# Quantised-input transposes moved to the gate/up PSUM tile and into the front phase, with the last down projection and the Pool work re-ordered around them

A Trainium2 kernel in raw Bass, reviewed for correctness before it was run.

## The reference

~~~python
import numpy as np
import jax
import jax.numpy as jnp
def _softmax(x, axis=-1):
    return jax.nn.softmax(x, axis=axis)
def _gelu(x):
    return jax.nn.gelu(x, approximate=True)
def _silu(x):
    return jax.nn.silu(x)
def _sigmoid(x):
    return jax.nn.sigmoid(x)
def _layernorm(x, axis=-1, eps=1e-05):
    m = jnp.mean(x, axis=axis, keepdims=True)
    v = jnp.var(x, axis=axis, keepdims=True)
    return (x - m) / jnp.sqrt(v + eps)
def _scatter_add(tgt, idx, src, axis=0):
    return tgt.at[idx].add(src)
def _segment_sum(src, seg, n):
    return jax.ops.segment_sum(src, seg, n)
kernel_name = 'mk_prb_d1_jaxref_r4_9f1a00'
def setup_inputs(seed: int=0):
    np.random.seed(seed)
    _w = jnp.asarray
    def _L0_attn_setup():
        import jax, jax.numpy as jnp
        import numpy as np
        B, T, C = (8, 512, 256)
        HS = 64
        H = C // HS
        LORA_R = 32
        TD_R = 64
        def _wkv6(r, k, v, w, u):
            n = r.shape[-1]
            decay = jnp.exp(-jnp.exp(w))
            def per_head(rt, kt, vt, dt, uh):
                def step(S, inp):
                    ri, ki, vi, di = inp
                    kv = ki[:, None] * vi[None, :]
                    y = ri @ (S + uh[:, None] * kv)
                    S = di[:, None] * S + kv
                    return (S, y)
                S0 = jnp.zeros((n, n), rt.dtype)
                _, ys = jax.lax.scan(step, S0, (rt, kt, vt, dt))
                return ys
            f = jax.vmap(per_head, in_axes=(0, 0, 0, 0, 0))
            f = jax.vmap(f, in_axes=(0, 0, 0, 0, None))
            return f(r, k, v, decay, u)
        key = jax.random.key(seed)
        ks = jax.random.split(key, 20)
        inp = {'x': jax.random.normal(ks[0], (B, T, C), jnp.float32), 'miu_x': jax.random.uniform(ks[1], (1, 1, C), jnp.float32), 'lambda_': jax.random.uniform(ks[2], (5, 1, 1, C), jnp.float32), 'A_lora': jax.random.normal(ks[3], (C, LORA_R * 5), jnp.float32) * 0.01, 'B_lora': jax.random.normal(ks[4], (5, LORA_R, C), jnp.float32) * 0.01, 'td_miu': -6.0 + 5.0 * jax.random.uniform(ks[5], (1, 1, C), jnp.float32), 'td_A': jax.random.normal(ks[6], (C, TD_R), jnp.float32) * 0.01, 'td_B': jax.random.normal(ks[7], (TD_R, C), jnp.float32) * 0.01, 'u': jax.random.normal(ks[8], (H, HS), jnp.float32) * 0.1, 'Wr': jax.random.normal(ks[9], (C, C), jnp.float32) * 0.02, 'Wk': jax.random.normal(ks[10], (C, C), jnp.float32) * 0.02, 'Wv': jax.random.normal(ks[11], (C, C), jnp.float32) * 0.02, 'Wg': jax.random.normal(ks[12], (C, C), jnp.float32) * 0.02, 'Wo': jax.random.normal(ks[13], (C, C), jnp.float32) * 0.02, 'gn_gamma': jnp.ones((C,), jnp.float32), 'gn_beta': jnp.zeros((C,), jnp.float32)}
        return inp
    _L0_attn_in = _L0_attn_setup()
    def _L0_ffn_setup():
        import jax, jax.numpy as jnp
        import numpy as np
        BLOCK = 16
        _GRID = jnp.array([0.0, 0.5, 1.0, 1.5, 2.0, 3.0, 4.0, 6.0], dtype=jnp.float32)
        _MID = jnp.array([0.25, 0.75, 1.25, 1.75, 2.5, 3.5, 5.0], dtype=jnp.float32)
        def fp4_quant_dequant(x):
            shape = x.shape
            xb = x.reshape(shape[:-1] + (shape[-1] // BLOCK, BLOCK))
            scale = jnp.max(jnp.abs(xb), axis=-1, keepdims=True) / 6.0
            scale = jnp.maximum(scale, jnp.float32(1e-12))
            xn = xb / scale
            idx = jnp.searchsorted(_MID, jnp.abs(xn))
            q = _GRID[idx] * jnp.sign(xn) * scale
            return q.reshape(shape)
        def fp4_linear(x, w):
            xq = fp4_quant_dequant(x)
            wq = fp4_quant_dequant(w)
            return jnp.einsum('bsk,nk->bsn', xq, wq)
        key = jax.random.key(seed)
        k1, k2, k3, k4 = jax.random.split(key, 4)
        H, I = (256, 704)
        x = jax.random.normal(k1, (4, 1024, H), dtype=jnp.float32)
        w_gate = jax.random.normal(k2, (I, H), dtype=jnp.float32) * 0.02
        w_up = jax.random.normal(k3, (I, H), dtype=jnp.float32) * 0.02
        w_down = jax.random.normal(k4, (H, I), dtype=jnp.float32) * 0.02
        return {'x': x, 'w_gate': w_gate, 'w_up': w_up, 'w_down': w_down}
    _L0_ffn_in = _L0_ffn_setup()
    _d = {'L0_attn_x': _L0_attn_in['x'], 'L0_attn_miu_x': _L0_attn_in['miu_x'], 'L0_attn_lambda_': _L0_attn_in['lambda_'], 'L0_attn_A_lora': _L0_attn_in['A_lora'], 'L0_attn_B_lora': _L0_attn_in['B_lora'], 'L0_attn_td_miu': _L0_attn_in['td_miu'], 'L0_attn_td_A': _L0_attn_in['td_A'], 'L0_attn_td_B': _L0_attn_in['td_B'], 'L0_attn_u': _L0_attn_in['u'], 'L0_attn_Wr': _L0_attn_in['Wr'], 'L0_attn_Wk': _L0_attn_in['Wk'], 'L0_attn_Wv': _L0_attn_in['Wv'], 'L0_attn_Wg': _L0_attn_in['Wg'], 'L0_attn_Wo': _L0_attn_in['Wo'], 'L0_attn_gn_gamma': _L0_attn_in['gn_gamma'], 'L0_attn_gn_beta': _L0_attn_in['gn_beta'], 'L0_ffn_w_gate': _L0_ffn_in['w_gate'], 'L0_ffn_w_up': _L0_ffn_in['w_up'], 'L0_ffn_w_down': _L0_ffn_in['w_down']}
    _x0 = _d['L0_attn_x']
    _d['L0_attn_x'] = jax.random.normal(jax.random.fold_in(jax.random.key(seed), 1), (4, 1024, 256), dtype=_x0.dtype)
    del _x0
    return _d
def reference(L0_attn_x, L0_attn_miu_x, L0_attn_lambda_, L0_attn_A_lora, L0_attn_B_lora, L0_attn_td_miu, L0_attn_td_A, L0_attn_td_B, L0_attn_u, L0_attn_Wr, L0_attn_Wk, L0_attn_Wv, L0_attn_Wg, L0_attn_Wo, L0_attn_gn_gamma, L0_attn_gn_beta, L0_ffn_w_gate, L0_ffn_w_up, L0_ffn_w_down):
    def _L0_attn_ref(x, miu_x, lambda_, A_lora, B_lora, td_miu, td_A, td_B, u, Wr, Wk, Wv, Wg, Wo, gn_gamma, gn_beta):
        import jax, jax.numpy as jnp
        import numpy as np
        B, T, C = (8, 512, 256)
        HS = 64
        H = C // HS
        LORA_R = 32
        TD_R = 64
        def _wkv6(r, k, v, w, u):
            n = r.shape[-1]
            decay = jnp.exp(-jnp.exp(w))
            def per_head(rt, kt, vt, dt, uh):
                def step(S, inp):
                    ri, ki, vi, di = inp
                    kv = ki[:, None] * vi[None, :]
                    y = ri @ (S + uh[:, None] * kv)
                    S = di[:, None] * S + kv
                    return (S, y)
                S0 = jnp.zeros((n, n), rt.dtype)
                _, ys = jax.lax.scan(step, S0, (rt, kt, vt, dt))
                return ys
            f = jax.vmap(per_head, in_axes=(0, 0, 0, 0, 0))
            f = jax.vmap(f, in_axes=(0, 0, 0, 0, None))
            return f(r, k, v, decay, u)
        b, t, c = x.shape
        h, n = u.shape
        x_last = jnp.pad(x, ((0, 0), (1, 0), (0, 0)))[:, :t]
        dxa = x_last - x
        xm = x + dxa * miu_x
        lora_h = jnp.tanh(xm @ A_lora).reshape(b, t, 5, -1)
        miu = lambda_ + jnp.einsum('btfi,fic->fbtc', lora_h, B_lora)
        xx = x[None] + dxa[None] * miu
        w_in, k_in, v_in, r_in, g_in = xx
        k = k_in @ Wk.T
        v = v_in @ Wv.T
        r = r_in @ Wr.T
        g = jax.nn.silu(g_in @ Wg.T)
        w = td_miu + jnp.tanh(w_in @ td_A) @ td_B
        def to_heads(z):
            return z.reshape(b, t, h, n).transpose(0, 2, 1, 3)
        y = _wkv6(to_heads(r), to_heads(k), to_heads(v), to_heads(w), u)
        y = y.transpose(0, 2, 1, 3)
        eps = 1e-05 * h
        mean = y.mean(-1, keepdims=True)
        var = y.var(-1, keepdims=True)
        yn = (y - mean) * jax.lax.rsqrt(var + eps)
        yn = yn * gn_gamma.reshape(h, n) + gn_beta.reshape(h, n)
        yn = yn.reshape(b, t, c)
        return yn * g @ Wo.T
    def _L0_ffn_ref(x, w_gate, w_up, w_down):
        import jax, jax.numpy as jnp
        import numpy as np
        BLOCK = 16
        _GRID = jnp.array([0.0, 0.5, 1.0, 1.5, 2.0, 3.0, 4.0, 6.0], dtype=jnp.float32)
        _MID = jnp.array([0.25, 0.75, 1.25, 1.75, 2.5, 3.5, 5.0], dtype=jnp.float32)
        def fp4_quant_dequant(x):
            shape = x.shape
            xb = x.reshape(shape[:-1] + (shape[-1] // BLOCK, BLOCK))
            scale = jnp.max(jnp.abs(xb), axis=-1, keepdims=True) / 6.0
            scale = jnp.maximum(scale, jnp.float32(1e-12))
            xn = xb / scale
            idx = jnp.searchsorted(_MID, jnp.abs(xn))
            q = _GRID[idx] * jnp.sign(xn) * scale
            return q.reshape(shape)
        def fp4_linear(x, w):
            xq = fp4_quant_dequant(x)
            wq = fp4_quant_dequant(w)
            return jnp.einsum('bsk,nk->bsn', xq, wq)
        gate = fp4_linear(x, w_gate)
        y = fp4_linear(x, w_up)
        h = jax.nn.silu(gate) * y
        return fp4_linear(h, w_down)
    x = L0_attn_x
    xn = _layernorm(x, axis=-1)
    x = x + _L0_attn_ref(xn, L0_attn_miu_x, L0_attn_lambda_, L0_attn_A_lora, L0_attn_B_lora, L0_attn_td_miu, L0_attn_td_A, L0_attn_td_B, L0_attn_u, L0_attn_Wr, L0_attn_Wk, L0_attn_Wv, L0_attn_Wg, L0_attn_Wo, L0_attn_gn_gamma, L0_attn_gn_beta) + _L0_ffn_ref(xn, L0_ffn_w_gate, L0_ffn_w_up, L0_ffn_w_down)
    return x
_drawn_inputs = setup_inputs
def setup_inputs(seed=0):
    import zlib
    import numpy as np
    out = dict(_drawn_inputs(seed))
    spreads = {'L0_attn_gn_gamma': (1.0, 0.6), 'L0_attn_gn_beta': (0.0, 0.8)}
    factors = {'L0_attn_miu_x': 8.0,
     'L0_attn_A_lora': 8.0,
     'L0_attn_B_lora': 8.0,
     'L0_attn_td_A': 64.0,
     'L0_attn_td_B': 64.0,
     'L0_attn_u': 48.205}
    for name, (base, spread) in spreads.items():
        noise = np.random.default_rng([zlib.crc32(name.encode()), seed]).standard_normal(out[name].shape)
        drawn = base * np.exp(spread * noise) if base else spread * noise
        out[name] = jnp.asarray(drawn.astype(out[name].dtype))
    for name, factor in factors.items():
        out[name] = (out[name] * factor).astype(out[name].dtype)
    return out
~~~

## The kernel before

This version passed the check below.

Parts that the change does not touch are left out, as marked.

~~~python
from contextlib import ExitStack
import concourse.bass as bass
from concourse import mybir
F32 = mybir.dt.float32
I32 = mybir.dt.int32
U32 = mybir.dt.uint32
ALU = mybir.AluOpType
ACT = mybir.ActivationFunctionType
AX = mybir.AxisListType
P = 128
B, T, C = 4, 1024, 256
L = 128
CHUNKS = T // L
HALVES = C // P
HS = 64
H = C // HS
UNITS = B * H
N = B * L
R_LORA, TD_R, MIXES = 32, 64, 5
I = 704
BLOCK = 16
HI = I // 2
NB = HI // BLOCK
MASKED = 5
KT = -(-I // P)
REST = I - (KT - 1) * P
PIECE = I
PIECES = 3 * C * I // P // PIECE
GU_TILES = 2 * I // P
LEVELS = [1 << n for n in range(7)]
W_MIX, K_MIX, V_MIX, R_MIX, G_MIX = range(MIXES)
LN_EPS = 1e-5
GN_EPS = 1e-5 * H
MAGIC = 1.5 * 2.0 ** 22
BELOW = 1.0 - 2.0 ** -24
EXPONENT = 0x7F800000
MIU_X, LAMBDA, TD_MIU, U_BONUS, GAMMA, BETA = 0, 2, 12, 14, 16, 18
VECS = 20
HBS = HALVES * B
DT_AT = {m: 2 * HBS * L - 2 * HBS * L // m for m in LEVELS + [L]}
MASK_AT = {m: L - L // m for m in LEVELS}
# ... lines 42 to 64 left out
def build(nc, x, vecs, w_lora, b_lora, td_a, td_b, w_proj, w_gu, w_dn, ident, masks, head_ones, out):
    with ExitStack() as ctx:
        def sb(name, shape, dt=F32):
            return ctx.enter_context(nc.sbuf_tensor(name, shape, dt))
# ... lines 69 to 123 left out
        pair = [ctx.enter_context(nc.psum_tensor(f"pair{n}", [P, 1024], F32)) for n in range(2)]
        ft = ctx.enter_context(nc.psum_tensor("ft", [P, 1024], F32))
        gu = ctx.enter_context(nc.psum_tensor("gu", [P, 1024], F32))
        dn = ft[:, 768:1024]
        def sem(name):
            return ctx.enter_context(nc.semaphore(name))
# ... lines 130 to 134 left out
        s_gu, s_trh, s_dn, s_wt = sem("s_gu"), sem("s_trh"), sem("s_dn"), sem("s_wt")
        s_res, s_xnt, s_lh, s_xqt, s_tdh, s_dec = sem("s_res"), sem("s_xnt"), sem("s_lh"), sem("s_xqt"), sem("s_tdh"), sem("s_dec")
        s_k, s_v, s_r, s_g, s_ktok, s_z0 = sem("s_k"), sem("s_v"), sem("s_r"), sem("s_g"), sem("s_ktok"), sem("s_z0")
        s_sg, s_hxt, s_wev, s_keep = sem("s_sg"), sem("s_hxt"), sem("s_wev"), sem("s_keep")
        s_init, s_lnvar, s_xn, s_xm, s_mix, s_tree = sem("s_init"), sem("s_lnvar"), sem("s_xn"), sem("s_xm"), sem("s_mix"), sem("s_tree")
        s_bon, s_rup, s_msk, s_y, s_gnvar, s_state = sem("s_bon"), sem("s_rup"), sem("s_msk"), sem("s_y"), sem("s_gnvar"), sem("s_state")
        s_z, s_xqn, s_att, s_hm, s_hqn, s_fo, s_wq = sem("s_z"), sem("s_xqn"), sem("s_att"), sem("s_hm"), sem("s_hqn"), sem("s_fo"), sem("s_wq")
        s_clear, s_pinit, s_dx, s_xx, s_rk, s_kup, s_vb = sem("s_clear"), sem("s_pinit"), sem("s_dx"), sem("s_xx"), sem("s_rk"), sem("s_kup"), sem("s_vb")
        s_lnr, s_yn, s_xq, s_hx, s_wsc = sem("s_lnr"), sem("s_yn"), sem("s_xq"), sem("s_hx"), sem("s_wsc")
# ... lines 144 to 147 left out
        CONST_LOADS = 11
# ... lines 149 to 157 left out
        def _(sp):
# ... lines 159 to 163 left out
            def store(step):
                sp.wait_ge(s_att, through(step))
                sp.wait_ge(s_fo, through(step, 4))
                sp.dma_start(out_v[step], ot[:]).then_inc(s_store, 16)
            load(0)
            sp.wait_ge(s_clear, 1)
            sp.dma_start(vec[:], vecs).then_inc(s_const, 16)
            sp.dma_start(ident_sb[:], ident).then_inc(s_const, 16)
            sp.dma_start(walora[:, :, 0:MIXES * R_LORA], w_lora.rearrange("(h p) c -> p h c", p=P)).then_inc(s_const, 16)
            for f in range(4):
# ... lines 174 to 191 left out
        @block.tensor
        def _(pe):
            def head_transposes(step):
                pe.wait_ge(s_xn, through(step))
                for h in range(HALVES):
                    for b in range(B):
                        at = h * N + b * L
                        t = pe.transpose(pair[1][:, at:at + L], xn[:, b, h * P:(h + 1) * P], ident_sb[:])
                t.then_inc(s_txn, 1)
            def head_transposes_q(step):
                pe.wait_ge(s_xq, through(step))
                if later(step):
                    pe.wait_ge(s_fo, before(step, 4))
                for h in range(HALVES):
                    for b in range(B):
                        at = h * N + b * L
                        t = pe.transpose(ft[:, at:at + L], xq[:, b * C + h * P:b * C + (h + 1) * P], ident_sb[:])
                t.then_inc(s_txq, 1)
            def mix(f, to):
                for h in range(HALVES):
                    mm = pe.matmul(to[:, h * N:(h + 1) * N], wblora[:, f, h * P:(h + 1) * P], lh[:, f // 4, :], start=True, stop=True)
                mm.then_inc(s_miu, 1)
            def project(to, w, f):
                for h in range(HALVES):
                    for k in range(HALVES):
                        mm = pe.matmul(to[:, h * N:(h + 1) * N], wproj[:, w, k, h * P:(h + 1) * P], xx[:, f, k, :],
                                       start=(k == 0), stop=(k == HALVES - 1))
                return mm
            def gate_up(step, u):
                b, hh = u // 2, u % 2
                if u == 0:
                    pe.wait_ge(s_xqt, through(step))
                    if later(step):
                        pe.wait_ge(s_hm, before(step, 8))
                else:
                    pe.wait_ge(s_hm, before(step, 8) + u)
                for part in range(2):
                    for k in range(HALVES):
                        c0 = part * I + hh * HI
                        mm = pe.matmul(gu[:, part * 512:part * 512 + HI], xqt[:, k, b * L:(b + 1) * L],
                                       wgu[:, k, c0:c0 + HI], start=(k == 0), stop=(k == HALVES - 1))
                mm.then_inc(s_gu, 1)
            def hidden_transposes(step, b):
                pe.wait_ge(s_hx, before(step, 8) + 2 * b + 2)
                if b == 0:
                    pe.wait_ge(s_xqt, through(step))
                else:
                    pe.wait_ge(s_fo, before(step, 4) + b)
                for t in range(KT):
                    w = P if t < KT - 1 else REST
                    tr = pe.transpose(ft[0:w, t * P:(t + 1) * P], hx[:, b % 2, t * P:t * P + w], ident_sb[:])
                tr.then_inc(s_trh, 1)
            def down(step, b):
                pe.wait_ge(s_hxt, before(step, 4) + b + 1)
                for t in range(KT):
                    w = P if t < KT - 1 else REST
                    mm = pe.matmul(dn, hxt[0:w, t, :], wdn[0:w, t, :], start=(t == 0), stop=(t == KT - 1))
                mm.then_inc(s_dn, 1)
            def level(step, n):
                m = LEVELS[n]
                if n == 0:
                    pe.wait_ge(s_g, through(step))
                    pe.wait_ge(s_rk, through(step))
                else:
                    pe.wait_ge(s_rup, before(step, 7) + n)
                    pe.wait_ge(s_kup, before(step, 7) + n)
# ... lines 258 to 262 left out
                for hb in range(HBS):
                    odd = rr[:, hb].rearrange("p q (n two m) -> p q n two m", two=2, m=m)[:, :, :, 1, :]
                    mm = pe.matmul(to[:, hb * P:(hb + 1) * P].rearrange("p (q n m) -> p q n m", q=2, m=m), kk[:, hb, :], odd,
                                   start=True, stop=True)
                mm.then_inc(s_lev, 1)
            def front(step, mixing=True, tail=True):
                prev = step - 1
                if tail:
# ... lines 271 to 275 left out
                    for hb in range(HBS):
                        h, b = hb // B, hb % B
                        for hp in range(2):
                            u, c0 = 2 * hb + hp, h * P + hp * HS
                            pe.matmul(pair[0][:, u * HS:(u + 1) * HS], att[:, u, :], vv[:, b, c0:c0 + HS], start=True, stop=False)
                            mm = pe.matmul(pair[0][:, u * HS:(u + 1) * HS], rr[:, hb, hp, :], state[:, hb, :], start=False, stop=True)
                    mm.then_inc(s_ymm, 1)
                    if mixing:
                        pe.wait_ge(s_xnt, through(step))
                    for hb in range(HBS):
                        t = pe.transpose(pair[1][:, hb * P:(hb + 1) * P], kk[:, hb, :], ident_sb[:])
                    t.then_inc(s_tk, 1)
                    gate_up(prev, 4)
# ... lines 289 to 297 left out
                if tail:
                    pe.wait_ge(s_ktok, through(prev))
                    for hb in range(HBS):
                        h, b = hb // B, hb % B
                        mm = pe.matmul(pair[1][:, hb * P:(hb + 1) * P], ktok[:, hb, :], vv[:, b, h * P:(h + 1) * P], start=True, stop=True)
                    mm.then_inc(s_kv, 1)
                if mixing:
                    pe.wait_ge(s_lh, through(step))
                    mix(W_MIX, pair[0])
                    if tail:
                        pe.wait_ge(s_state, through(prev))
                    else:
                        pe.wait_ge(s_xnt, through(step))
                    mix(K_MIX, pair[1])
# ... lines 312 to 324 left out
                if tail:
                    hidden_transposes(prev, 2)
                if mixing:
                    pe.wait_ge(s_mix, before(step, 5) + 3)
                    for h in range(HALVES):
                        mm = pe.matmul(pair[1][:, h * N:(h + 1) * N], wtdb[:, h * P:(h + 1) * P], tdh[:], start=True, stop=True)
                    mm.then_inc(s_wmm, 1)
                if tail:
# ... lines 333 to 335 left out
                    for hb in range(HBS):
                        h, b = hb // B, hb % B
                        t = pe.transpose(pair[0][:, hb * P:(hb + 1) * P], yy[:, b, h * P:(h + 1) * P], ident_sb[:])
                    t.then_inc(s_tyn, 1)
                    down(prev, 2)
                    gate_up(prev, 6)
                if mixing:
                    pe.wait_ge(s_dec, through(step))
                    mix(R_MIX, pair[1])
                    if tail:
                        pe.wait_ge(s_z0, through(prev))
                    else:
                        pe.wait_ge(s_k, through(step))
                    pe.wait_ge(s_xx, before(step, 5) + 3)
# ... lines 350 to 354 left out
                if tail:
                    if mixing:
                        pe.wait_ge(s_mix, before(step, 5) + 4)
                    else:
                        pe.wait_ge(s_state, through(prev))
                    pe.wait_ge(s_z, through(prev))
# ... lines 361 to 366 left out
                if mixing:
                    pe.wait_ge(s_v, through(step))
                    mix(G_MIX, pair[0])
                    if tail:
                        pe.wait_ge(s_att, through(prev))
                    else:
                        pe.wait_ge(s_mix, before(step, 5) + 4)
                    pe.wait_ge(s_xx, before(step, 5) + 4)
                    project(pair[1], 2, R_MIX).then_inc(s_rmm, 1)
                    pe.wait_ge(s_mix, before(step, 5) + 5)
                    pe.wait_ge(s_xx, before(step, 5) + 5)
                    project(pair[0], 3, G_MIX).then_inc(s_gmm, 1)
                if tail:
                    hidden_transposes(prev, 3)
                    down(prev, 3)
                if mixing:
                    pe.wait_ge(s_rk, through(step))
                    for hb in range(HBS):
                        mm = pe.matmul(pair[1][:, 2 * hb:2 * hb + 2], rk[:, hb, :], bonus_w[:, hb // B, :], start=True, stop=True)
                    mm.then_inc(s_bonmm, 1)
            def levels(step, more=True):
                level(step, 0)
                head_transposes_q(step)
                level(step, 1)
                gate_up(step, 0)
                level(step, 2)
                gate_up(step, 1)
                level(step, 3)
                gate_up(step, 2)
                level(step, 4)
                hidden_transposes(step, 0)
                gate_up(step, 3)
                level(step, 5)
                down(step, 0)
                level(step, 6)
                if more:
                    pe.wait_ge(s_keep, before(step, 2) + 1)
                    head_transposes(step + 1)
                hidden_transposes(step, 1)
                down(step, 1)
            pe.wait_ge(s_const, 16 * CONST_LOADS)
            head_transposes(0)
            front(0, tail=False)
            for g, (pieces, tiles) in enumerate(weight_groups):
                pe.wait_ge(s_wsc, pieces)
                if g >= 2:
                    pe.wait_ge(s_wev, g - 1)
                to = ft if g % 2 else gu
                for slot, (c0, w) in enumerate(tiles):
                    t = pe.transpose(to[0:w, slot * P:(slot + 1) * P], raw[:, c0:c0 + w], ident_sb[:])
                t.then_inc(s_wt, 1)
            pe.wait_ge(s_wev, len(weight_groups))
            levels(0)
            front(1)
            levels(1)
            with pe.Fori(2, CHUNKS - 1) as step:
                front(step)
                levels(step)
            front(CHUNKS - 1)
            levels(CHUNKS - 1, more=False)
            front(CHUNKS, mixing=False)
        @block.scalar
        def _(act):
            def head_xnt(step):
                act.wait_ge(s_txn, through(step))
                if later(step):
                    act.wait_ge(s_xx, before(step, 5))
                    act.wait_ge(s_xm, before(step))
                    act.copy(xnt[:, :, 0:1], xnt[:, :, L:L + 1]).then_inc(act_own, act_did.one())
                    act.wait_ge(act_own, act_did.total())
                act.copy(xnt0, pair[1][:].rearrange("p (n t) -> p n t", t=L)).then_inc(s_xnt, 1)
            def head_xqt(step):
                act.wait_ge(s_txq, through(step))
                if later(step):
                    act.wait_ge(s_gu, before(step, 8))
                act.copy(xqt[:], ft[:].rearrange("p (h n) -> p h n", h=HALVES)).then_inc(s_xqt, 1)
            def head_xn(step):
                act.wait_ge(s_lnr, through(step))
                if later(step):
                    act.wait_ge(s_txn, before(step))
                    act.wait_ge(s_xqn, before(step))
                for b in range(B):
                    ins = act.activation(xn[:, b, :], xl[:, b, :], ACT.Identity, bias=lns[:, 2, b:b + 1], scale=lns[:, 3, b:b + 1])
                    if b < B - 1:
                        ins.then_inc(act_own, act_did.one())
                ins.then_inc(s_xn, 1)
            def keep_block(step, n):
                m = LEVELS[n]
                act.wait_ge(s_msk, through(step, MASKED))
                act.wait_ge(s_lev, before(step, 7) + n + 1)
                for pair_of in range(L // (2 * m)):
                    keys, queries = slice(2 * m * pair_of, 2 * m * pair_of + m), slice(2 * m * pair_of + m, 2 * m * (pair_of + 1))
                    src = pair[n % 2][keys].rearrange("p (u n m) -> p u n m", u=UNITS, m=m)[:, :, pair_of, :]
                    ins = act.copy(att[keys, :, queries], src)
                    if pair_of < L // (2 * m) - 1:
                        ins.then_inc(act_own, act_did.one())
                ins.then_inc(s_keep, 1)
            def silu(step, u):
                act.wait_ge(s_gu, before(step, 8) + u + 1)
                if u >= 2:
                    act.wait_ge(s_hm, before(step, 8) + u - 1)
                elif later(step):
                    act.wait_ge(s_hm, before(step, 8))
                act.activation(sg[:, u % 2, :], gu[:, 0:HI], ACT.Silu).then_inc(s_sg, 1)
            def hidden(step, b):
                act.wait_ge(s_trh, before(step, 4) + b + 1)
                if b:
                    act.wait_ge(s_dn, before(step, 4) + b)
                elif later(step):
                    act.wait_ge(s_dn, before(step, 4))
                act.copy(hxt[:, 0:KT - 1, :], ft[:, 0:(KT - 1) * P].rearrange("p (t n) -> p t n", n=P)).then_inc(act_own, act_did.one())
                act.copy(hxt[0:REST, KT - 1, :], ft[0:REST, (KT - 1) * P:KT * P]).then_inc(s_hxt, 1)
            def both(ap):
                return ap.rearrange("p (h n) -> p h n", h=HALVES)
            def front(step, mixing=True, tail=True):
                prev = step - 1
                if tail:
                    act.wait_ge(s_tk, through(prev))
                    if later(prev):
                        act.wait_ge(s_kv, before(prev))
                    act.copy(ktok[:], pair[1][:].rearrange("p (n i) -> p n i", i=P)).then_inc(s_ktok, 1)
                    silu(prev, 4)
                if mixing:
# ... lines 490 to 495 left out
                if mixing:
# ... lines 497 to 501 left out
                    if later(step):
                        act.wait_ge(s_tk, before(step))
                    act.copy(kk[:], pair[0][:].rearrange("p (n t) -> p n t", t=L)).then_inc(s_k, 1)
                if tail:
                    hidden(prev, 2)
                if mixing:
                    act.wait_ge(s_wmm, through(step))
# ... lines 509 to 529 left out
                if mixing:
                    act.wait_ge(s_vmm, through(step))
                    if later(step):
                        act.wait_ge(s_kv, before(step))
                        act.wait_ge(s_ymm, before(step))
                        act.wait_ge(s_vb, before(step))
                    act.copy(vv[:], pair[0][:].rearrange("p (b c) -> p b c", b=B)).then_inc(s_v, 1)
                if tail:
                    silu(prev, 7)
                if mixing:
# ... lines 540 to 542 left out
                    for q in range(2):
                        rows = slice(q * HS, q * HS + HS)
                        ins = act.copy(rr[rows, :, q, :], pair[1][rows, :].rearrange("p (n t) -> p n t", t=L))
                        if q == 0:
                            ins.then_inc(act_own, act_did.one())
                    ins.then_inc(s_r, 1)
                    act.wait_ge(s_gmm, through(step))
                    if later(step):
                        act.wait_ge(s_z, before(step))
                    act.activation(gg[:], both(pair[0][:]), ACT.Silu).then_inc(s_g, 1)
                if tail:
                    hidden(prev, 3)
                if mixing:
                    act.wait_ge(s_xl, through(step, 16))
                    if later(step):
                        act.wait_ge(s_att, before(step))
                    act.copy(fo[:], xl[:]).then_inc(s_res, 1)
            def levels(step, more=True):
                head_xqt(step)
                silu(step, 0)
                silu(step, 1)
                silu(step, 2)
                hidden(step, 0)
                silu(step, 3)
                if more:
                    head_xn(step + 1)
                keep_block(step, 5)
                if more:
                    head_xnt(step + 1)
                keep_block(step, 6)
                hidden(step, 1)
            act.wait_ge(s_pinit, 1)
            head_xn(0)
            act.wait_ge(s_const, 16 * CONST_LOADS)
            head_xnt(0)
            front(0, tail=False)
            for g, (_, tiles) in enumerate(weight_groups):
                act.wait_ge(s_wt, g + 1)
                src, n = (ft if g % 2 else gu), len(tiles) // 2
                if 4 * g < GU_TILES:
                    act.copy(wgu[:, :, 4 * g * P:(4 * g + n) * P].rearrange("p h (j c) -> p j h c", c=P),
                             src[:, 0:2 * n * P].rearrange("p (j h c) -> p j h c", h=HALVES, c=P)).then_inc(s_wev, 1)
                elif tiles[-1][1] == P:
                    act.copy(wdn[:, 0:n, :], src[:, 0:n * C].rearrange("p (t c) -> p t c", c=C)).then_inc(s_wev, 1)
                else:
                    act.copy(wdn[:, KT - n:KT - 1, :], src[:, 0:(n - 1) * C].rearrange("p (t c) -> p t c", c=C)).then_inc(act_own, act_did.one())
                    act.copy(wdn[0:REST, KT - 1, :], src[0:REST, (n - 1) * C:n * C]).then_inc(s_wev, 1)
            levels(0)
            act_did.next_step(1)
            front(1)
            levels(1)
            with act.Fori(2, CHUNKS - 1) as step:
                act_did.next_step(step)
                front(step)
                levels(step)
            act_did.next_step(CHUNKS - 1)
            front(CHUNKS - 1)
            levels(CHUNKS - 1, more=False)
            front(CHUNKS, mixing=False)
        @block.vector
        def _(v):
            def quantise(src, vbuf, mbuf, sc):
                blocks = src.rearrange("p (n k) -> p n k", k=BLOCK)
                v.tensor_reduce(sc[:, 0, :], blocks, AX.X, ALU.max, apply_absolute_value=True).then_inc(dve_own, dve_did.one())
                v.wait_ge(dve_own, dve_did.total())
                v.tensor_scalar(sc[:, 0, :], sc[:, 0, :], 1.0 / 6.0, 1e-12, ALU.mult, ALU.max).then_inc(dve_own, dve_did.one())
# ... lines 609 to 617 left out
                return v.scalar_tensor_tensor(vbuf, vbuf, BELOW, mbuf, ALU.mult, ALU.add)
            def weight_piece(n):
                if n == 0:
                    v.wait_ge(s_raw, 64)
                if n >= 2:
                    v.wait_ge(s_wsc, n - 1)
                if n == 5:
                    v.wait_ge(s_xq, 1)
                vbuf, mbuf = (xv[:, 0:PIECE], xmg[:, 0:PIECE]) if n % 2 else (hv[:].rearrange("p u c -> p (u c)"), hmg[:].rearrange("p u c -> p (u c)"))
                quantise(raw[:, n * PIECE:(n + 1) * PIECE], vbuf, mbuf, wsc[:, n % 2]).then_inc(s_wq, 1)
            def combine(st, o, count, eps, sign=1):
# ... lines 629 to 645 left out
            def head_quant(step):
                v.wait_ge(s_xn, through(step))
                if later(step):
                    v.wait_ge(s_xq, before(step))
                else:
                    v.wait_ge(s_wsc, 4)
                quantise(xn[:].rearrange("p b c -> p (b c)"), xv[:], xmg[:], xsc).then_inc(s_xqn, 1)
# ... lines 653 to 672 left out
            def ffn_unit(step, u):
                v.wait_ge(s_sg, before(step, 8) + u + 1)
                v.tensor_tensor(hm[:], gu[:, 512:512 + HI], sg[:, u % 2, :], ALU.mult).then_inc(s_hm, 1)
                v.wait_ge(s_hm, before(step, 8) + u + 1)
                if u >= 2:
                    v.wait_ge(s_hx, before(step, 8) + u - 1)
# ... lines 679 to 682 left out
                quantise(hm[:], hv[:, u % 2, :], hmg[:, u % 2, :], hsc[:, u % 2]).then_inc(s_hqn, 1)
            def add_down(step, b):
                v.wait_ge(s_dn, before(step, 4) + b + 1)
                v.wait_ge(s_res, through(step))
                to = fo if b < B - 1 else ot
                if b == B - 1:
                    v.wait_ge(s_att, through(step))
                v.tensor_tensor(to[:, b, :], dn, to[:, b, :], ALU.add).then_inc(s_fo, 1)
            def rescale_queries(step, n):
                m = LEVELS[n]
# ... lines 693 to 719 left out
            def front(step, mixing=True, tail=True):
# ... lines 721 to 726 left out
                if tail:
                    add_down(prev, 1)
                    v.wait_ge(s_ymm, through(prev))
                    v.wait_ge(s_vb, through(prev))
# ... lines 731 to 755 left out
                if tail:
                    ffn_unit(prev, 5)
                else:
                    weight_piece(2)
                if mixing:
                    stream(step, V_MIX, 2, pair[1])
                    if not tail:
                        weight_piece(3)
                    head_quant(step)
                if tail:
                    v.wait_ge(s_z0, through(prev))
                    v.tensor_tensor(zz[:], zz[:], gg[:], ALU.mult).then_inc(s_z, 1)
                    add_down(prev, 2)
                if mixing:
                    stream(step, R_MIX, 3, pair[1])
                if tail:
                    ffn_unit(prev, 6)
                    v.wait_ge(s_omm, through(prev))
                    v.wait_ge(s_fo, before(prev, 4) + 3)
                    if later(prev):
                        v.wait_ge(s_store, before(prev, 16))
                    v.tensor_tensor(ot[:], pair[1][:].rearrange("p (b c) -> p b c", b=B), fo[:], ALU.add).then_inc(s_att, 1)
                if mixing:
                    if not tail:
                        weight_piece(4)
                    stream(step, G_MIX, 4, pair[0])
                if tail:
# ... lines 783 to 785 left out
                    for m in LEVELS:
                        two = dt[:, DT_AT[m]:DT_AT[m] + HBS * L // m].rearrange("p (n two) -> p n two", two=2)
                        ins = v.tensor_tensor(dt[:, DT_AT[2 * m]:DT_AT[2 * m] + HBS * L // (2 * m)], two[:, :, 0], two[:, :, 1], ALU.mult)
                        if m < LEVELS[-1]:
                            ins.then_inc(dve_own, dve_did.one())
                            v.wait_ge(dve_own, dve_did.total())
                    ins.then_inc(s_tree, 1)
                    v.wait_ge(s_r, through(step))
                    v.wait_ge(s_k, through(step))
                    if later(step):
                        v.wait_ge(s_bonmm, before(step))
                    v.tensor_tensor(rk[:], pair[1][:].rearrange("p (n t) -> p n t", t=L), kk[:], ALU.mult).then_inc(s_rk, 1)
                if tail:
                    add_down(prev, 3)
                else:
                    weight_piece(5)
            def levels(step, more=True):
                v.wait_ge(s_tree, through(step))
                rescale_queries(step, 0)
                v.wait_ge(s_bonmm, through(step))
                if later(step):
                    v.wait_ge(s_vb, before(step))
                v.tensor_copy(bon[:].rearrange("p b (h q) -> p h b q", q=2), pair[1][:, 0:UNITS].rearrange("p (h b q) -> p h b q", b=B, q=2)).then_inc(s_bon, 1)
                keep_level(step, 0)
                rescale_queries(step, 1)
                keep_level(step, 1)
                ffn_unit(step, 0)
                rescale_queries(step, 2)
                keep_level(step, 2)
                ffn_unit(step, 1)
                rescale_queries(step, 3)
                keep_level(step, 3)
                ffn_unit(step, 2)
                rescale_queries(step, 4)
                keep_level(step, 4)
                if more:
                    head_stats(step + 1)
                ffn_unit(step, 3)
                rescale_queries(step, 5)
                add_down(step, 0)
                rescale_queries(step, 6)
            v.wait_ge(s_pinit, 1)
            head_stats(0)
            v.wait_ge(s_const, 16 * CONST_LOADS)
            v.wait_ge(s_raw, 64)
            for h in range(HALVES):
                v.tensor_scalar(bonus_w[:, h, :], bonus_w[:, h, :], vec[:, U_BONUS + h:U_BONUS + h + 1], None, ALU.mult).then_inc(dve_own, dve_did.one())
            front(0, tail=False)
            levels(0)
            dve_did.next_step(1)
            front(1)
            levels(1)
            with v.Fori(2, CHUNKS - 1) as step:
                dve_did.next_step(step)
                front(step)
                levels(step)
            dve_did.next_step(CHUNKS - 1)
            front(CHUNKS - 1)
            levels(CHUNKS - 1, more=False)
            front(CHUNKS, mixing=False)
        @block.gpsimd
        def _(pool):
# ... lines 848 to 852 left out
            def head_scale(step):
                pool.wait_ge(s_xqn, through(step))
                if later(step):
                    pool.wait_ge(s_txq, before(step))
                pool.tensor_tensor(xq[:], xv[:], xmg[:], ALU.subtract).then_inc(pool_own, pool_did.one())
                pool.wait_ge(pool_own, pool_did.total())
                q3 = xq[:].rearrange("p (n k) -> p n k", k=BLOCK)
                pool.tensor_tensor(q3, q3, bcast(xsc[:, 0, :], BLOCK), ALU.mult).then_inc(s_xq, 1)
            def shift(step):
# ... lines 862 to 870 left out
            def scale_hidden(step, u):
                pool.wait_ge(s_hqn, before(step, 8) + u + 1)
                if u % 2 == 0 and u >= 4:
                    pool.wait_ge(s_trh, before(step, 4) + u // 2 - 1)
                elif u % 2 == 0 and later(step):
                    pool.wait_ge(s_trh, before(step, 4))
                to = hx[:, (u // 2) % 2, (u % 2) * HI:(u % 2 + 1) * HI]
# ... lines 878 to 881 left out
            def scale_weights(n):
                pool.wait_ge(s_wq, n + 1)
                piece = raw[:, n * PIECE:(n + 1) * PIECE]
                vbuf, mbuf = (xv[:, 0:PIECE], xmg[:, 0:PIECE]) if n % 2 else (hv[:].rearrange("p u c -> p (u c)"), hmg[:].rearrange("p u c -> p (u c)"))
                pool.tensor_tensor(piece, vbuf, mbuf, ALU.subtract).then_inc(pool_own, pool_did.one())
                pool.wait_ge(pool_own, pool_did.total())
                blocks = piece.rearrange("p (n k) -> p n k", k=BLOCK)
                pool.tensor_tensor(blocks, blocks, bcast(wsc[:, n % 2, 0, :], BLOCK), ALU.mult).then_inc(s_wsc, 1)
            def rescale_keys(step, n):
                m = LEVELS[n]
                pool.wait_ge(s_lev, before(step, 7) + n + 1)
# ... lines 893 to 898 left out
                if m > 1:
                    pool.tensor_tensor(k, k, bcast(over, m), ALU.mult).then_inc(pool_own, pool_did.one())
                    pool.tensor_tensor(r, r, bcast(before_r, m), ALU.mult).then_inc(s_kup, 1)
                else:
                    pool.tensor_tensor(k[:, :, 0], k[:, :, 0], over, ALU.mult).then_inc(pool_own, pool_did.one())
                    pool.tensor_tensor(r[:, :, :, 0], r[:, :, :, 0], before_r, ALU.mult).then_inc(s_kup, 1)
            def front(step, mixing=True, tail=True):
                prev = step - 1
                y3 = yy[:].rearrange("p b (h j) -> p (b h) j", j=HS)
                if mixing:
                    shift(step)
                if tail:
# ... lines 911 to 913 left out
                    scale_hidden(prev, 4)
                else:
                    scale_weights(0)
                    scale_weights(1)
# ... lines 918 to 920 left out
                if tail:
                    pool.wait_ge(pool_own, pool_did.total())
                    pool.tensor_tensor(y3, y3, bcast(gns[:, 3, :], HS), ALU.mult).then_inc(s_yn, 1)
                    scale_hidden(prev, 5)
                else:
                    scale_weights(2)
                if mixing:
                    add_x(step, V_MIX, 2)
                    if not tail:
                        scale_weights(3)
                    head_scale(step)
                if mixing:
                    add_x(step, R_MIX, 3)
                if tail:
                    scale_hidden(prev, 6)
                else:
                    scale_weights(4)
                if mixing:
                    add_x(step, G_MIX, 4)
                if tail:
                    scale_hidden(prev, 7)
                else:
                    scale_weights(5)
            def levels(step, more=True):
                pool.wait_ge(s_tree, through(step))
                pool.wait_ge(s_rk, through(step))
                rescale_keys(step, 0)
                rescale_keys(step, 1)
                scale_hidden(step, 0)
                rescale_keys(step, 2)
                scale_hidden(step, 1)
                rescale_keys(step, 3)
                pool.wait_ge(s_v, through(step))
                pool.wait_ge(s_bon, through(step))
                if later(step):
                    pool.wait_ge(s_y, before(step))
                pool.tensor_tensor(vb[:].rearrange("p b (h j) -> p (b h) j", j=HS), vv[:].rearrange("p b (h j) -> p (b h) j", j=HS),
                                   bcast(bon[:].rearrange("p b h -> p (b h)"), HS), ALU.mult).then_inc(s_vb, 1)
                scale_hidden(step, 2)
                rescale_keys(step, 4)
                if more:
                    head_rstd(step + 1)
                scale_hidden(step, 3)
                rescale_keys(step, 5)
                rescale_keys(step, 6)
            pool.memset(walora[:], 0.0)
            pool.memset(wblora[:], 0.0)
            pool.memset(wtda[:], 0.0)
            pool.memset(wtdb[:], 0.0).then_inc(s_clear, 1)
            pool.memset(expo[:], -0.5)
            pool.memset(xnt[:, :, 0:1], 0.0)
            pool.memset(state[:], 0.0)
            pool.memset(rr[:], 0.0)
            pool.memset(att[:], 0.0).then_inc(s_pinit, 1)
            pool.wait_ge(s_pinit, 1)
            head_rstd(0)
            front(0, tail=False)
            levels(0)
            pool_did.next_step(1)
            front(1)
            levels(1)
            with pool.Fori(2, CHUNKS - 1) as step:
                pool_did.next_step(step)
                front(step)
                levels(step)
            pool_did.next_step(CHUNKS - 1)
            front(CHUNKS - 1)
            levels(CHUNKS - 1, more=False)
            front(CHUNKS, mixing=False)
def kernel(**inputs):
    import numpy as np
# ... lines 992 to 1018 left out
    }
    nc = bacc.Bacc("TRN2", target_bir_lowering=False, num_devices=1)
    args = [nc.dram_tensor(f"in_{n}", v.shape, mybir.dt.from_np(v.dtype), kind="ExternalInput").ap() for n, v in arrays.items()]
    out = nc.dram_tensor("out", (B, T, C), F32, kind="ExternalOutput").ap()
# ... lines 1023 to 1026 left out
~~~

## The change

The change takes the transposes of the quantised input off the critical level chain. They now land in `gu`, at the end of `front(step)`, once the previous chunk's gate/up results have been consumed, and ScalarE copies `xqt` out there. The freed slot after level 0 takes the previous chunk's last down projection and its add into `ot`. GpSimd runs its key rescales ahead of the hidden scaling, and the second hidden block is transposed and copied before the next chunk's head transposes.

~~~diff
--- before.py
+++ after.py
@@ -200,13 +200,13 @@
                 t.then_inc(s_txn, 1)
             def head_transposes_q(step):
                 pe.wait_ge(s_xq, through(step))
                 if later(step):
-                    pe.wait_ge(s_fo, before(step, 4))
+                    pe.wait_ge(s_hm, before(step, 8))
                 for h in range(HALVES):
                     for b in range(B):
                         at = h * N + b * L
-                        t = pe.transpose(ft[:, at:at + L], xq[:, b * C + h * P:b * C + (h + 1) * P], ident_sb[:])
+                        t = pe.transpose(gu[:, at:at + L], xq[:, b * C + h * P:b * C + (h + 1) * P], ident_sb[:])
                 t.then_inc(s_txq, 1)
             def mix(f, to):
                 for h in range(HALVES):
                     mm = pe.matmul(to[:, h * N:(h + 1) * N], wblora[:, f, h * P:(h + 1) * P], lh[:, f // 4, :], start=True, stop=True)
@@ -220,10 +220,8 @@
             def gate_up(step, u):
                 b, hh = u // 2, u % 2
                 if u == 0:
                     pe.wait_ge(s_xqt, through(step))
-                    if later(step):
-                        pe.wait_ge(s_hm, before(step, 8))
                 else:
                     pe.wait_ge(s_hm, before(step, 8) + u)
                 for part in range(2):
                     for k in range(HALVES):
@@ -232,12 +230,12 @@
                                        wgu[:, k, c0:c0 + HI], start=(k == 0), stop=(k == HALVES - 1))
                 mm.then_inc(s_gu, 1)
             def hidden_transposes(step, b):
                 pe.wait_ge(s_hx, before(step, 8) + 2 * b + 2)
-                if b == 0:
-                    pe.wait_ge(s_xqt, through(step))
-                else:
+                if b:
                     pe.wait_ge(s_fo, before(step, 4) + b)
+                elif later(step):
+                    pe.wait_ge(s_fo, before(step, 4))
                 for t in range(KT):
                     w = P if t < KT - 1 else REST
                     tr = pe.transpose(ft[0:w, t * P:(t + 1) * P], hx[:, b % 2, t * P:t * P + w], ident_sb[:])
                 tr.then_inc(s_trh, 1)
@@ -377,17 +375,20 @@
                     pe.wait_ge(s_xx, before(step, 5) + 5)
                     project(pair[0], 3, G_MIX).then_inc(s_gmm, 1)
                 if tail:
                     hidden_transposes(prev, 3)
-                    down(prev, 3)
                 if mixing:
                     pe.wait_ge(s_rk, through(step))
                     for hb in range(HBS):
                         mm = pe.matmul(pair[1][:, 2 * hb:2 * hb + 2], rk[:, hb, :], bonus_w[:, hb // B, :], start=True, stop=True)
                     mm.then_inc(s_bonmm, 1)
-            def levels(step, more=True):
+                    head_transposes_q(step)
+                else:
+                    down(prev, 3)
+            def levels(step, more=True, tail=True):
                 level(step, 0)
-                head_transposes_q(step)
+                if tail:
+                    down(step - 1, 3)
                 level(step, 1)
                 gate_up(step, 0)
                 level(step, 2)
                 gate_up(step, 1)
@@ -398,26 +399,28 @@
                 gate_up(step, 3)
                 level(step, 5)
                 down(step, 0)
                 level(step, 6)
+                hidden_transposes(step, 1)
                 if more:
                     pe.wait_ge(s_keep, before(step, 2) + 1)
                     head_transposes(step + 1)
-                hidden_transposes(step, 1)
                 down(step, 1)
             pe.wait_ge(s_const, 16 * CONST_LOADS)
             head_transposes(0)
             front(0, tail=False)
             for g, (pieces, tiles) in enumerate(weight_groups):
                 pe.wait_ge(s_wsc, pieces)
+                if g == 0:
+                    pe.wait_ge(s_xqt, 1)
                 if g >= 2:
                     pe.wait_ge(s_wev, g - 1)
                 to = ft if g % 2 else gu
                 for slot, (c0, w) in enumerate(tiles):
                     t = pe.transpose(to[0:w, slot * P:(slot + 1) * P], raw[:, c0:c0 + w], ident_sb[:])
                 t.then_inc(s_wt, 1)
             pe.wait_ge(s_wev, len(weight_groups))
-            levels(0)
+            levels(0, tail=False)
             front(1)
             levels(1)
             with pe.Fori(2, CHUNKS - 1) as step:
                 front(step)
@@ -438,9 +441,9 @@
             def head_xqt(step):
                 act.wait_ge(s_txq, through(step))
                 if later(step):
                     act.wait_ge(s_gu, before(step, 8))
-                act.copy(xqt[:], ft[:].rearrange("p (h n) -> p h n", h=HALVES)).then_inc(s_xqt, 1)
+                act.copy(xqt[:], gu[:].rearrange("p (h n) -> p h n", h=HALVES)).then_inc(s_xqt, 1)
             def head_xn(step):
                 act.wait_ge(s_lnr, through(step))
                 if later(step):
                     act.wait_ge(s_txn, before(step))
@@ -552,26 +555,26 @@
                     act.activation(gg[:], both(pair[0][:]), ACT.Silu).then_inc(s_g, 1)
                 if tail:
                     hidden(prev, 3)
                 if mixing:
+                    head_xqt(step)
                     act.wait_ge(s_xl, through(step, 16))
                     if later(step):
                         act.wait_ge(s_att, before(step))
                     act.copy(fo[:], xl[:]).then_inc(s_res, 1)
-            def levels(step, more=True):
-                head_xqt(step)
+            def levels(step, more=True, tail=True):
                 silu(step, 0)
                 silu(step, 1)
                 silu(step, 2)
                 hidden(step, 0)
                 silu(step, 3)
                 if more:
                     head_xn(step + 1)
                 keep_block(step, 5)
+                hidden(step, 1)
                 if more:
                     head_xnt(step + 1)
                 keep_block(step, 6)
-                hidden(step, 1)
             act.wait_ge(s_pinit, 1)
             head_xn(0)
             act.wait_ge(s_const, 16 * CONST_LOADS)
             head_xnt(0)
@@ -586,9 +589,9 @@
                     act.copy(wdn[:, 0:n, :], src[:, 0:n * C].rearrange("p (t c) -> p t c", c=C)).then_inc(s_wev, 1)
                 else:
                     act.copy(wdn[:, KT - n:KT - 1, :], src[:, 0:(n - 1) * C].rearrange("p (t c) -> p t c", c=C)).then_inc(act_own, act_did.one())
                     act.copy(wdn[0:REST, KT - 1, :], src[0:REST, (n - 1) * C:n * C]).then_inc(s_wev, 1)
-            levels(0)
+            levels(0, tail=False)
             act_did.next_step(1)
             front(1)
             levels(1)
             with act.Fori(2, CHUNKS - 1) as step:
@@ -794,20 +797,22 @@
                     v.wait_ge(s_k, through(step))
                     if later(step):
                         v.wait_ge(s_bonmm, before(step))
                     v.tensor_tensor(rk[:], pair[1][:].rearrange("p (n t) -> p n t", t=L), kk[:], ALU.mult).then_inc(s_rk, 1)
-                if tail:
+                    if not tail:
+                        weight_piece(5)
+                else:
                     add_down(prev, 3)
-                else:
-                    weight_piece(5)
-            def levels(step, more=True):
+            def levels(step, more=True, tail=True):
                 v.wait_ge(s_tree, through(step))
                 rescale_queries(step, 0)
                 v.wait_ge(s_bonmm, through(step))
                 if later(step):
                     v.wait_ge(s_vb, before(step))
                 v.tensor_copy(bon[:].rearrange("p b (h q) -> p h b q", q=2), pair[1][:, 0:UNITS].rearrange("p (h b q) -> p h b q", b=B, q=2)).then_inc(s_bon, 1)
                 keep_level(step, 0)
+                if tail:
+                    add_down(step - 1, 3)
                 rescale_queries(step, 1)
                 keep_level(step, 1)
                 ffn_unit(step, 0)
                 rescale_queries(step, 2)
@@ -830,9 +835,9 @@
             v.wait_ge(s_raw, 64)
             for h in range(HALVES):
                 v.tensor_scalar(bonus_w[:, h, :], bonus_w[:, h, :], vec[:, U_BONUS + h:U_BONUS + h + 1], None, ALU.mult).then_inc(dve_own, dve_did.one())
             front(0, tail=False)
-            levels(0)
+            levels(0, tail=False)
             dve_did.next_step(1)
             front(1)
             levels(1)
             with v.Fori(2, CHUNKS - 1) as step:
@@ -940,29 +945,29 @@
                 if tail:
                     scale_hidden(prev, 7)
                 else:
                     scale_weights(5)
-            def levels(step, more=True):
+            def levels(step, more=True, tail=True):
                 pool.wait_ge(s_tree, through(step))
                 pool.wait_ge(s_rk, through(step))
                 rescale_keys(step, 0)
                 rescale_keys(step, 1)
+                rescale_keys(step, 2)
                 scale_hidden(step, 0)
-                rescale_keys(step, 2)
+                rescale_keys(step, 3)
                 scale_hidden(step, 1)
-                rescale_keys(step, 3)
                 pool.wait_ge(s_v, through(step))
                 pool.wait_ge(s_bon, through(step))
                 if later(step):
                     pool.wait_ge(s_y, before(step))
                 pool.tensor_tensor(vb[:].rearrange("p b (h j) -> p (b h) j", j=HS), vv[:].rearrange("p b (h j) -> p (b h) j", j=HS),
                                    bcast(bon[:].rearrange("p b h -> p (b h)"), HS), ALU.mult).then_inc(s_vb, 1)
+                rescale_keys(step, 4)
                 scale_hidden(step, 2)
-                rescale_keys(step, 4)
                 if more:
                     head_rstd(step + 1)
+                rescale_keys(step, 5)
                 scale_hidden(step, 3)
-                rescale_keys(step, 5)
                 rescale_keys(step, 6)
             pool.memset(walora[:], 0.0)
             pool.memset(wblora[:], 0.0)
             pool.memset(wtda[:], 0.0)
@@ -974,9 +979,9 @@
             pool.memset(att[:], 0.0).then_inc(s_pinit, 1)
             pool.wait_ge(s_pinit, 1)
             head_rstd(0)
             front(0, tail=False)
-            levels(0)
+            levels(0, tail=False)
             pool_did.next_step(1)
             front(1)
             levels(1)
             with pool.Fori(2, CHUNKS - 1) as step:
~~~

## The check

The check is the build for the chip, then a run in the instruction-level simulator with its race detector on. The run must end, and the outputs must be finite and agree with the reference within bounds. The ways it can end:

A. it passes
B. a data race: two accesses to the same memory (SBUF, PSUM or DRAM) that nothing orders, a PSUM bank conflict among them
C. a semaphore race: a wait that different increments can meet, or an increment or clear that is not ordered with a wait and can change what the wait sees
D. deadlock or hang: instructions wait on each other for ever, whether the build finds the cycle, the simulator stops, or the run times out
E. NaN or inf turns up in an output or on the way
F. wrong values: finite, but they differ from the reference by more than the check allows
G. a read of memory that was never written or still holds another tile's data, or an access out of bounds
H. the build refuses the kernel: no space, an operand or instruction that the hardware rules do not allow, or a check of the builder such as low-precision accumulation
I. the chip stops the program with an error

## The review, before the run

**`gu`, the riskiest move.** It now carries gate/up results, the transposed `xq` and the weight transposes.
- Before `head_transposes_q(step)` writes it, PE waits for `s_hm` at `before(step, 8)`, so all eight VectorE products of the previous chunk have read `gu`. Each product waited for its `s_sg`, so ScalarE's reads are covered too.
- `head_xqt` reads `gu` after `s_txq`, and `gate_up(step, 0)` waits for `s_xqt`. Dropping its own `s_hm` wait is safe, because PE has already passed that value earlier in its program.
- In chunk 0, weight group 0 also writes `gu`. The new `if g == 0: pe.wait_ge(s_xqt, 1)` protects ScalarE's read, and `gate_up(0, 0)` follows the wait for all `s_wev`.

**`ft` and `dn`.** `hidden_transposes` fills columns 0 to 767, and `dn` is 768 to 1023, sharing the second bank.
- `down(prev, 3)` waits for `s_hxt` at 4·prev+4, so ScalarE has left `ft`.
- The next writer is `hidden_transposes(step, 0)`. It waits for `s_fo` at 4·step, the value that the delayed `add_down(step - 1, 3)` produces.
- In chunk 0 the `s_wev` wait covers the weight groups. No accumulation group in that bank is split by a transpose.

**`hxt`, `xqt`, `xq`.** `hidden(step, 0)` waits for `s_dn` at 4·step, after the delayed `down`. `head_xqt` waits for `s_gu` at 8·step. `head_scale` waits for `s_txq` of the previous chunk. All three are closed.

**`fo` and `ot`.** ScalarE now refills `fo` before `add_down(prev, 3)` runs. That call uses `to = fo if b < B - 1 else ot`, so b=3 touches only `ot`. The refill waits for `s_att`, and the attention add that raises it waits for `s_fo` at 4·prev+3. `store` needs `s_fo` at `through(step, 4)`, and the next full write of `ot` waits for `s_store`.

**Counts.** `down(·, 3)` and `add_down(·, 3)` run once per chunk: chunks 0 to 6 in `levels(step)` with step 1 to 7, and chunk 7 in `front(CHUNKS, mixing=False)` through the `else`. `levels(0, tail=False)` skips them. `head_transposes_q` and `head_xqt` run eight times each, in the mixing fronts. No own-semaphore increment moves across a step boundary, so the `*_did` bases hold.

**Deadlock: end of front.** PE waits for `s_rk`, then `s_xq` and `s_hm`. All come from work that does not need `s_xqt(step)`. In chunk 0, GpSimd's `head_scale(0)` needs `weight_piece(3)` and `head_quant(0)`, both ahead of `rk` on VectorE.

**Deadlock: levels.**
- Level n needs `s_kup` at n. Only keys 0 to 2 now precede hidden 0 and only keys 0 to 3 precede hidden 1, and `hidden_transposes(step, 0)` after level 4 needs exactly hidden 0 and 1.
- `ffn_unit(2)` needs `s_hx`+1, which follows keys 2 and so level 2. VectorE has already seen level 3 by then.
- `hidden_transposes(step, 1)` needs hidden 3 (after keys 5) and `add_down(0)` (after level 5). Neither waits for ScalarE's `hidden(step, 1)`.
- ScalarE's new order, block 5, hidden 1, `head_xnt`, block 6, matches PE's: level 6, hidden transposes, head transposes, `down`.
- SP's store is released by `add_down(step - 1, 3)`, which precedes `head_stats(step + 1)` on VectorE, so the next load is not trapped.

**GpSimd order.** Adjacent key rescales lose the `pool_own` wait of an intervening `scale_hidden`. Each still waits for `s_lev` at n+1, which follows `s_kup` of the previous rescale. Keys 0→1 and 5→6 were already adjacent in the version that passed.

**Numerics.** Arithmetic, shapes and dtypes are unchanged. The copy reads all 1024 columns of `gu`, which eight 128-column transposes wrote.

**Least trusted place.** Chunk 0 writes `xqt` before the weight transposes have read `raw`. That is unsafe only if the two share SBUF, and the allocations are not shown. The SP loop and some level waits are not shown either.

Chances: A 88%, B 4%, C 1%, D 3%, E 0.5%, F 2%, G 0.5%, H 0.5%, I 0.5%.

Forecast: A

## The result

The version passed the check.

## Which parts matter

Each of these was run through the same check:

- the change without its part at lines 204 to 225 (from `pe.wait_ge(s_fo, before(step, 4))`) of the kernel before: read memory that it had not written, or went out of bounds ("RuntimeError: Attempt to read data for psum tensor gu (id: 4) accessed memory that's uninitialized")
- the change without its part at lines 405 to 442 (from `hidden_transposes(step, 1)`) of the kernel before: read memory that it had not written, or went out of bounds ("RuntimeError: Attempt to read data for psum tensor ft (id: 3) accessed memory that's partially uninitialized")

## Why

The change holds because the producer, the consumer and the guards of `gu` and `ft` all moved together. The pass decides the outcome. The two runs with a part left out show that the move of the transposed `xq` has two ends.

**`gu`, both ends.** PE now writes `t = pe.transpose(gu[:, at:at + L], ...)`. ScalarE reads `act.copy(xqt[:], gu[:].rearrange(...))` after `act.wait_ge(s_txq, through(step))`.
- Without the part at lines 204 to 225, PE still fills `ft` while ScalarE copies `gu`. The check stopped with "psum tensor gu (id: 4) accessed memory that's uninitialized". This fits `head_xqt(0)`, since nothing before it writes `gu` in that variant.
- Without the part at lines 405 to 442, PE fills `gu` while ScalarE copies `ft`. The check stopped on `ft`, "partially uninitialized". The message does not name the instruction; the first ScalarE read of `ft` in the printed code would be `head_xqt(0)`.

**`gu`, earlier users.** Eight gate/up units per chunk are written to `gu` by PE and read from it by ScalarE and VectorE. `pe.wait_ge(s_hm, before(step, 8))` now stands in `head_transposes_q`, so all eight products of the previous chunk are done before it is overwritten. `gate_up(step, 0)` comes later in PE's program, so it needs only `s_xqt`. Had the old `s_fo` wait been left there, PE would have waited for `add_down(step - 1, 3)`, which needs the `down(step - 1, 3)` that PE now issues only later, in `levels(step)`: by the printed order, a hang (not run).

**Chunk 0.** Weight group 0 also writes `gu`, right after the first transposes. `if g == 0: pe.wait_ge(s_xqt, 1)` keeps it behind ScalarE's copy. Without that line alone, PE could overwrite columns being read (not run). ScalarE's `head_xqt(0)` precedes its weight copies in code order, so the wait makes no cycle.

**`ft` and the late `down`.** `dn` is columns 768 to 1023 of `ft`. `down(step - 1, 3)` now runs after `level(step, 0)`, and VectorE's `add_down(step - 1, 3)` after `keep_level(step, 0)`. The next PE write to `ft` is `hidden_transposes(step, 0)`, which now waits `s_fo` at `before(step, 4)`, the count that this add completes. Keeping the old `s_xqt` wait there would have left the add ordered before that write only indirectly, for example through `s_hx` and VectorE's program order (not run).

**Counts.** `down(·, 3)` and its add run once per chunk: chunks 0 to 6 from `levels(1)` to `levels(7)`, chunk 7 from the `else` in `front(CHUNKS, mixing=False)`. `levels(0, tail=False)` suppresses a ninth call; leaving the default would have called `down(-1, 3)` before any block existed (not run alone).

**`fo` and `ot`.** ScalarE may refill `fo` before the late add runs. This is safe because block 3 picks `to = fo if b < B - 1 else ot`, and the refill waits for `s_att`.

**Not settled.** Each variant dropped several edits at once. The second also removed the group-0 wait, PE's `tail=False` and the deletion of the old `hidden_transposes(step, 1)` call at line 405. Both stopped at their first error. So no run isolates a single wait, the GpSimd re-order or the ScalarE re-order, and none shows a gain in speed.

## On a chip

No run on a chip is shown. The Trainium skill's PSUM page says that two engines meeting in one bank and quadrant raise an error rather than stall; the printed waits on `gu` and `ft` order those accesses, but several waits lie in lines left out. Chip timing is not settled by a simulator pass.

## The review in hindsight

The forecast of A was right. The step that decided it was tracing each user of `gu` and `ft` to a wait that reaches the right count. It found that PE passes `s_hm` at eight per chunk before the transposes, so "Dropping its own `s_hm` wait is safe, because PE has already passed that value earlier in its program." It also tied the new wait in `hidden_transposes(step, 0)` to the delayed add, and saw why the refill of `fo` does not collide with block 3.

The call count was worked out for every chunk, including the first and the last, where the calls differ from those of the other chunks.

The least trusted place, whether `xqt` shares SBUF with `raw`, rested on allocations that are left out. The pass reports no such conflict.

The review also covered the switch of `head_xqt` to `gu`: the copy follows `s_txq` and reads the 1024 columns that the eight transposes wrote. Both left-out runs broke that pairing and stopped on uninitialized PSUM; in the change as written its two ends agree.

## What to carry to other kernels

When a staged result moves to another PSUM tensor, check the writer and the reader as one edit: here a run with either end left behind stopped on a read of PSUM that was uninitialized in whole or in part. Then carry the guards across: the wait before the write must follow the last readers of the new tensor, and the old tensor needs a wait for its own remaining readers. Count calls on the first and last trips when a piece of work crosses a step boundary.
